# A change to a kernel

A Trainium2 kernel in raw Bass. Each change is traced through the code before it is run; then its result is given, and at the end why.

## The inputs

From the reference program:

~~~python
kernel_name = 'mk_conv_seq_d2_conv_nchw512_r4_d43c47'
~~~

The reference program's inputs, by name, type and shape:

~~~text
x: float32 [2, 128, 56, 56]
L0_conv_w_qs: float32 [128, 128]
L0_conv_b_qs: float32 [128]
L0_conv_w_vs: float32 [128, 128]
L0_conv_b_vs: float32 [128]
L0_conv_mix_w: float32 [2, 16]
L0_conv_w_out: float32 [128, 128]
L0_conv_bn_gamma: float32 [128]
L0_conv_bn_beta: float32 [128]
L1_conv_gamma: float32 [1, 128, 1, 1]
L1_conv_w_qkv: float32 [384, 128]
L1_conv_w_out: float32 [128, 128]
L1_conv_cpb_w0: float32 [32, 2]
L1_conv_cpb_b0: float32 [32]
L1_conv_cpb_w1: float32 [32, 32]
L1_conv_cpb_b1: float32 [32]
L1_conv_cpb_w2: float32 [8, 32]
L1_conv_cpb_b2: float32 [8]
~~~

## The kernel

This version passes the check below. Parts that the changes do not touch are left out, as marked.

~~~python
import numpy as np
import concourse.bass as bass
from concourse import mybir
from contextlib import ExitStack
F32, F16, BF16 = mybir.dt.float32, mybir.dt.float16, mybir.dt.bfloat16
ALU, ACT, AX = mybir.AluOpType, mybir.ActivationFunctionType, mybir.AxisListType
NB, C, H, W = 2, 128, 56, 56
N = H * W
HP = H // 2
NP = HP * HP
QB = 8 * W
UNITS = H // 8
QT = 2 * W
TILES = QB // QT
HD = 16
MAXROW = 48
D = 2 * H - 1
DR = D + 1
TROWS = 4
TC = TROWS * D
# ... lines 21 to 28 stand in the diff
C_ID, C_SEL, C_FLIP, C_ONE, C_QM, C_KM, C_MEAN, C_EPS, CW = 0, 128, 132, 188, 189, 191, 193, 321, 322
S_W0, S_W1, S_W2, S_B0, S_B1, S_B2, S_WQ, S_BQ, S_GBN, S_BETA, S_GLN, SW = (
    0, 64, 96, 128, 129, 130, 131, 259, 260, 261, 262, 263)
B_SUM, B_MEAN, B_LOG, B_TOP, B_EXP, B_DEN, B_GBN, BW = 0, 2, 4, 20, 28, 44, 52, 53
class Layer:
    def __init__(self, number, groups, key_tiles, key_rows, chunks, chunk):
# ... lines 35 to 42 stand in the diff
    eng.wait_ge(sem, count)
    eng.nop(nofuse=True).then_inc(sem, -count)
def build(nc, x, small, mixes, consts, wg0, wg1, out):
    ctx = ExitStack()
    with ctx:
        def sb(name, shape, dt=F32):
            return ctx.enter_context(nc.sbuf_tensor(name, shape, dt))
        def sem(name):
            return ctx.enter_context(nc.semaphore(name))
        xsrc = sb("xsrc", [C, N])
        xacc = sb("xacc", [C, NB * N])
        cst = sb("cst", [128, CW])
        sml = sb("sml", [128, SW])
        bar = sb("bar", [128, BW])
        pi = sb("pi", [128, 8])
        wg = sb("wg", [128, WG])
        wout = sb("wout", [128, C])
# ... lines 60 to 69 stand in the diff
        sums = sb("sums", [128, QB])
        scaled = sb("scaled", [128, QB])
# ... lines 72 to 78 stand in the diff
        pooled = early[:, 0:NP]
# ... lines 80 to 86 stand in the diff
        t_hi = nc.dram_tensor("t_hi", (8, DR * D), F16)
        t_lo = nc.dram_tensor("t_lo", (8, DR * D), F16)
        t_bf = nc.dram_tensor("t_bf", (8, DR * D), BF16)
        g_bias = nc.dram_tensor("g_bias", (8, QT, D * W), F16)
        g_max = nc.dram_tensor("g_max", (8, QT, (D - 1) * W), BF16)
        small_loaded, xacc_loaded, pos_made = sem("small_loaded"), sem("xacc_loaded"), sem("pos_made")
        pos_steps, logs_made = sem("pos_steps"), sem("logs_made")
        net_mm, net_act, net_dve = sem("net_mm"), sem("net_act"), sem("net_dve")
        table_made, table_stored, spread = sem("table_made"), sem("table_stored"), sem("spread")
        sums_of_x, pi_mm, pi_act, pi_dve = sem("sums_of_x"), sem("pi_mm"), sem("pi_act"), sem("pi_dve")
# ... lines 97 to 115 stand in the diff
        sel = cst[:, C_SEL:C_SEL + 4]
        mean = cst[:, C_MEAN:C_MEAN + 128]
        def key_chunks(ly):
            return (N // QB, QB) if ly.biased else (2, NP // 2)
        def key_columns(ly, p, n, rows):
            if ly.biased:
                return keys[rows, p, n * 512:(n + 1) * 512].rearrange("k (a c) -> k a c", c=64)[:, :, 0:W]
            return keys[rows, p, n * (NP // 2):(n + 1) * (NP // 2)]
        block = ctx.enter_context(nc.Block())
        @block.sync
        def _(sp):
# ... lines 127 to 132 left out
            for t, tab in ((t_hi, tab_hi), (t_lo, tab_lo), (t_bf, tab_bf)):
                for j in range(4):
                    dst = bass.AP(tensor=t, offset=j * TC, ap=[[DR * D, 8], [4 * TC, ROUNDS], [1, TC]])
                    src = tab[32 * j:32 * j + 8, :].rearrange("h (r c) -> h r c", c=TC)
                    sp.dma_start(dst, src).then_inc(table_stored, 16)
            def group_load(packed, g):
                settle(sp, group_free, 1)
                sp.dma_start(wg[:, :], packed[bass.ds(g, 1)].rearrange("g c n -> c (g n)")).then_inc(wg_loaded, 16)
            with nc.sync.Fori(0, NB) as b:
                settle(sp, group_free, 1)
                sp.dma_start(xsrc[:, :], x[bass.ds(b, 1)].rearrange("b c n -> c (b n)")).then_inc(xsrc_loaded, 16)
                sp.nop(nofuse=True).then_inc(group_free, 1)
# ... lines 145 to 165 stand in the diff
            sp.wait_ge(out_stored, NB * 16)
        @block.gpsimd
# ... lines 168 to 187 stand in the diff
            pe.wait_ge(small_loaded, 48)
            pe.wait_ge(pos_steps, 3)
            for r in range(ROUNDS):
# ... lines 191 to 199 left out
                for depth, w in ((1, S_W1), (2, S_W2)):
                    pe.wait_ge(net_dve, 2 * r + depth)
                    for j in range(4):
                        q = slice(32 * j, 32 * j + 32)
                        last = mm(P[q, depth, 0:TC], sml[q, w:w + 32], lots[q, 4 + depth, 0:TC], start=True, stop=True)
                    last.then_inc(net_mm, 1)
            pe.wait_ge(sums_of_x, 1)
            mm(P[:, 3, 0:2], sml[:, S_WQ:S_WQ + 128], bar[:, B_SUM:B_SUM + 2], start=True, stop=True).then_inc(pi_mm, 1)
            pe.wait_ge(pi_act, 1)
            for k in range(8):
# ... lines 210 to 311 stand in the diff
                        rows = W if ly.biased else QT
                        at = kt * QT + e * W
                        last = mm(P[64 * e:64 * e + rows, bank, 64 * slot:64 * slot + 64], src[:, at:at + rows],
# ... lines 315 to 322 stand in the diff
                for n in range(UNITS):
                    pe.wait_ge(ln_sq, n + 1)
                    mm(P[:, n, 0:QB], mean, lots[:, n, :], start=True, stop=True).then_inc(ln_var, 1)
                settle(pe, ln_sq, UNITS)
            def layer(ly):
                with nc.tensor.Fori(0, NB) as b:
                    if ly.biased:
                        layer_norm(b)
# ... lines 331 to 341 stand in the diff
            layer(L1)
        @block.scalar
        def _(act):
            A = nc.scalar.activation
            act.wait_ge(small_loaded, 48)
            act.wait_ge(pos_steps, 1)
            A(pos[:, 2, :], pos[:, 1, :], ACT.Ln, bias=1.0).then_inc(logs_made, 1)
# ... lines 349 to 353 left out
            for h in range(8):
                base = h * DR * D
                for half, t in enumerate((t_hi, t_lo)):
                    src = bass.AP(tensor=t, offset=base, ap=[[1, W], [D, D], [1, W]])
                    dst = bass.AP(tensor=g_bias, offset=(h * QT + half * W) * D * W, ap=[[D * W, W], [W, D], [1, W]])
                    act.dma_start(dst, src).then_inc(spread, 16)
                for a in range(2):
                    src = bass.AP(tensor=t_bf, offset=base + a * D, ap=[[1, W], [D, D - 1], [1, W]])
                    dst = bass.AP(tensor=g_max, offset=(h * QT + a * W) * (D - 1) * W,
                                  ap=[[(D - 1) * W, W], [W, D - 1], [1, W]])
                    act.dma_start(dst, src).then_inc(spread, 16)
            act.wait_ge(pi_mm, 1)
            A(bar[:, B_MEAN:B_MEAN + 2], P[:, 3, 0:2], ACT.Identity, bias=sml[:, S_BQ:S_BQ + 1], scale=1.0 / N)\
# ... lines 367 to 402 stand in the diff
                    A(lots[:, n, :], xsrc[:, n * QB:(n + 1) * QB], ACT.Square).then_inc(ln_sq, 1)
                settle(act, ln_cent, UNITS)
                for n in range(UNITS):
                    act.wait_ge(ln_var, n + 1)
                    A(lots[:, n, :], P[:, n, 0:QB], ACT.Sqrt, bias=cst[:, C_EPS:C_EPS + 1]).then_inc(ln_sd, 1)
                settle(act, ln_var, UNITS)
            def layer(ly):
                with nc.scalar.Fori(0, NB) as b:
                    if ly.biased:
# ... lines 412 to 422 stand in the diff
        def _(dve):
            V = nc.vector
            V.memset(P[:, 6, :], 0.0)
            V.memset(negmax[:, :, :, :], 0.0)
# ... lines 427 to 432 stand in the diff
                                   op0=ALU.mult, op1=ALU.max).then_inc(pos_steps, 1)
            V.tensor_scalar(pos[:, 3, :], pos[:, 0, :], 1.0, -1.0, ALU.min, ALU.max).then_inc(pos_steps, 1)
            dve.wait_ge(logs_made, 1)
            dve.wait_ge(pos_steps, 2)
            V.tensor_tensor(pos[:, 4, :], pos[:, 2, :], pos[:, 3, :], ALU.mult).then_inc(pos_steps, 1)
# ... lines 438 to 463 left out
            V.reciprocal(bar[:, B_TOP:B_TOP + 8], bar[:, B_DEN:B_DEN + 8]).then_inc(pi_dve, 1)
            dve.wait_ge(pi_dve, 6)
            V.tensor_tensor(pi[:, :], bar[:, B_EXP:B_EXP + 8], bar[:, B_TOP:B_TOP + 8], ALU.mult).then_inc(pi_dve, 1)
# ... lines 467 to 526 stand in the diff
                                       in1=cst[:, C_ONE:C_ONE + 1].broadcast_to([128, 2]), op0=ALU.mult, op1=ALU.add)
                if ly.biased:
                    V.tensor_copy(wout[:, :], wg[:, OW:OW + 128]).then_inc(wg_ready, 1)
                else:
                    V.tensor_tensor(wout[:, :], wg[:, OW:OW + 128], pi[:, bass.ds(2 * g + b, 1)].broadcast_to([128, 128]),
                                    ALU.mult).then_inc(wg_ready, 1)
                chunks, width = key_chunks(ly)
# ... lines 534 to 546 stand in the diff
                        rows = slice(64 * e, 64 * e + W) if ly.biased else slice(0, QT)
                        size = W if ly.biased else QT
                        last = V.tensor_tensor(
                            vals[rows, 7 * m:7 * m + 7, :, 0:HD],
                            P[rows, 4 + m, 0:448].rearrange("k (a s d) -> k a s d", s=4, d=HD),
                            wg[rows, BV:BV + 64].rearrange("k (s d) -> k s d", d=HD).unsqueeze(1)
# ... lines 553 to 558 stand in the diff
                px = pooled.rearrange("c (y x) -> c y x", x=HP)
                steps = [
                    lambda: V.tensor_tensor(tall, img[:, :, 0::2], img[:, :, 1::2], ALU.add),
                    lambda: V.tensor_tensor(tall[:, :, 1:HP], tall[:, :, 1:HP], img[:, :, 1:W - 2:2], ALU.add),
# ... lines 563 to 573 left out
            def layer_norm(b):
# ... lines 575 to 583 left out
                for n in range(UNITS):
                    dve.wait_ge(ln_own, n + 1)
                    cols = slice(n * QB, (n + 1) * QB)
                    last = V.scalar_tensor_tensor(out=xsrc[:, cols], in0=xsrc[:, cols], scalar=sml[:, S_GLN:S_GLN + 1],
                                                  in1=lots[:, n, :], op0=ALU.mult, op1=ALU.mult)
                last.then_inc(source_ready, 1)
                settle(dve, ln_own, UNITS)
            def layer(ly):
                with nc.vector.Fori(0, NB) as b:
                    if ly.biased:
                        layer_norm(b)
                    else:
# ... lines 596 to 614 stand in the diff
def kernel(**inputs):
    import numpy as _np
    import concourse.bacc as _bacc
# ... lines 618 to 691 left out
~~~

## The check

Each version is built for the chip and then run in the instruction-level simulator with its race detector on. The run must end, and the outputs must be finite and agree with the reference within bounds. A version can fail by a data race, a semaphore race, a deadlock, NaN or inf, wrong values, a read of memory that it has not written, or a refusal by the build. The simulator fills memory that was never written with NaN and refuses most reads of bytes that still belong to an earlier tile.

## Change 1, to the kernel above

~~~diff
--- before.py
+++ after.py
@@ -21,8 +21,8 @@
 ROUNDS = DR // (4 * TROWS)
 BROWS = H + 7
 MROWS = H + 6
-RING = 2
-SLOTS = 4
+HALVES = 4
+SPLIT = 31
 INV_BN = float(np.float32(1.0) / np.sqrt(np.float32(1.0 + 1e-5)))
 LN_EPS = 1e-5
 QW, KW, VW, OW, BV, BQ, BK, WG = 0, 256, 512, 576, 704, 768, 770, 772
@@ -35,8 +35,17 @@
         self.number, self.groups, self.key_tiles, self.key_rows = number, groups, key_tiles, key_rows
         self.chunks, self.chunk, self.biased = chunks, chunk, number == 1
         self.banks_of_values = key_tiles // 7
+        self.slots = 2 * key_tiles
         self.work = [(p, t, c) for p in range(2) for t in range(TILES) for c in range(chunks)]
-        self.upto = [len(self.work) * k // (key_tiles - 1) for k in range(key_tiles)]
+        self.upto = [min(len(self.work), -(-len(self.work) * (k + 1) // (self.slots - 2))) for k in range(self.slots)]
+    def ring(self, kt):
+        return 2 if self.key_tiles % 2 and kt == self.key_tiles - 1 else kt % 2
+    def values_before(self, kt, tail):
+        for back in range(1, self.key_tiles + 1):
+            if self.ring((kt - back) % self.key_tiles) == self.ring(kt):
+                break
+        before = kt - back
+        return before + 1 + tail if before >= 0 else (1 if before == -1 and tail else 0)
 L0 = Layer(0, 4, 7, QT, 2, NP // 2)
 L1 = Layer(1, 2, 28, 128, 7, QB)
 def settle(eng, sem, count):
@@ -60,10 +69,15 @@
         kbias = sb("kbias", [128, 2])
         keys = sb("keys", [128, 2, 28 * 128], F16)
         vals = sb("vals", [128, 28, 4, HD + 1])
-        qs = sb("qs", [128, 2, 2, QB], F16)
-        full = sb("full", [128, SLOTS, QB])
-        high = sb("high", [128, SLOTS, QB], F16)
-        probs = sb("probs", [128, RING, 4, QB])
+        q_next = sb("q_next", [128, 2, QB], F16)
+        q_one = sb("q_one", [128, 2, QB], F16)
+        q_kept = sb("q_kept", [128, 2, QB], F16)
+        q_two = sb("q_two", [128, 2, QB], F16)
+        high = sb("high", [128, HALVES, QB], F16)
+        eye16 = sb("eye16", [128, 128], F16)
+        less_q = sb("less_q", [128, 128], F16)
+        less_k = sb("less_k", [128, 128], F16)
+        probs = sb("probs", [128, 3, 4, QB])
         junk = sb("junk", [QT, 4, QB], BF16)
         maxes = sb("maxes", [QT, 2, TILES, 2, 7])
         negmax = sb("negmax", [QT, 2, TILES, 128])
@@ -72,7 +86,7 @@
         rden = sb("rden", [QT, TILES, 4])
         rwide = sb("rwide", [QT, TILES, 4, 32])
         flip = sb("flip", [QT, W], F16)
-        bstage = sb("bstage", [128, 2, 4, BROWS * W], F16)
+        bstage = sb("bstage", [128, 4, BROWS * W], F16)
         mstage = sb("mstage", [128, 2, 2, MROWS * W], BF16)
         P = ctx.enter_context(nc.psum_tensor("P", [128, 8, 512], F32))
         early = mstage[:, :, :, :].rearrange("p a s n -> p (a s n)").bitcast(F32)
@@ -80,7 +94,7 @@
         mix = early[:, 800:800 + 1024]
         pos = early[:, 1824:1824 + 5 * DR].rearrange("p (a n) -> p a n", n=DR)
         tall = early[:, 2400:2400 + H * HP].rearrange("p (y x) -> p y x", x=HP)
-        flat = bstage[:, :, :, :].rearrange("p a s n -> p (a s n)")
+        flat = bstage[:, :, :].rearrange("p s n -> p (s n)")
         tab_hi, tab_lo = flat[:, 0:ROUNDS * TC], flat[:, ROUNDS * TC:2 * ROUNDS * TC]
         tab_bf = flat[:, 2 * ROUNDS * TC:3 * ROUNDS * TC].bitcast(BF16)
         lots = probs[:, :, :, :].rearrange("p a s n -> p (a s) n")
@@ -97,19 +111,20 @@
         cleared, pool_steps = sem("cleared"), sem("pool_steps")
         xsrc_loaded, source_ready = sem("xsrc_loaded"), sem("source_ready")
         wg_loaded, wg_ready, group_free = sem("wg_loaded"), sem("wg_ready"), sem("group_free")
-        kproj, kfull, khigh = sem("kproj"), sem("kfull"), sem("khigh")
-        keys_even, keys_odd = sem("keys_even"), sem("keys_odd")
-        vproj, vals_made = sem("vproj"), sem("vals_made")
+        kproj, khigh, kmasked = sem("kproj"), sem("khigh"), sem("kmasked")
+        keys_made, vproj, vals_made = sem("keys_made"), sem("vproj"), sem("vals_made")
         ln_mean, ln_cent, ln_sq, ln_var, ln_sd, ln_own = (sem(n) for n in
             ("ln_mean", "ln_cent", "ln_sq", "ln_var", "ln_sd", "ln_own"))
-        qproj, qfull, qhigh, qs_made = sem("qproj"), sem("qfull"), sem("qhigh"), sem("qs_made")
-        scores_made, max_done = sem("scores_made"), sem("max_done")
-        neg_made, neg_turned, shifted = sem("neg_made"), sem("neg_turned"), sem("shifted")
+        qproj, qhigh, qmasked = sem("qproj"), sem("qhigh"), sem("qmasked")
+        q_first, q_both, q_handed = sem("q_first"), sem("q_both"), sem("q_handed")
+        scores_made, max_done, neg_made = sem("scores_made"), sem("max_done"), sem("neg_made")
+        neg_turned, shifted = sem("neg_turned"), sem("shifted")
         st_made, exp_done, pv_done, sums_made = sem("st_made"), sem("exp_done"), sem("pv_done"), sem("sums_made")
         den_made, rden_own = sem("den_made"), sem("rden_own")
         rden_made, rden_turned = sem("rden_made"), sem("rden_turned")
         scaled_made, yproj, added = sem("scaled_made"), sem("yproj"), sem("added")
-        bias_in, bias_free = [sem("bias_in0"), sem("bias_in1")], [sem("bias_free0"), sem("bias_free1")]
+        upper_in, upper_free = sem("upper_in"), sem("upper_free")
+        lower_in, lower_free = sem("lower_in"), sem("lower_free")
         mbias_in, mbias_free = [sem("mbias_in0"), sem("mbias_in1")], [sem("mbias_free0"), sem("mbias_free1")]
         all_added, out_stored = sem("all_added"), sem("out_stored")
         ident = cst[0:QT, C_ID:C_ID + QT]
@@ -145,21 +160,34 @@
                 with nc.sync.Fori(0, L0.groups) as g:
                     group_load(wg0, g)
             sp.wait_ge(spread, 8 * 4 * 16)
-            def stage(g, u, parity):
-                for p in range(2):
-                    settle(sp, mbias_free[p], 1)
-                    src = g_max[bass.ds(4 * g + 2 * p, 2), :, bass.ds(u * (8 * W), MROWS * W)]
-                    sp.dma_start(mstage[0:QT, p, :, :], src.rearrange("s p n -> p s n")).then_inc(mbias_in[p], 16)
-                settle(sp, bias_free[parity], 1)
-                src = g_bias[bass.ds(4 * g, 4), :, bass.ds(u * (8 * W), BROWS * W)]
-                sp.dma_start(bstage[0:QT, parity, :, :], src.rearrange("s p n -> p s n")).then_inc(bias_in[parity], 16)
+            def stage_max(g, u, p):
+                settle(sp, mbias_free[p], 1)
+                src = g_max[bass.ds(4 * g + 2 * p, 2), :, bass.ds(u * (8 * W), MROWS * W)]
+                sp.dma_start(mstage[0:QT, p, :, :], src.rearrange("s p n -> p s n")).then_inc(mbias_in[p], 16)
+            def stage_rows(g, u, lo, hi, free, arrived):
+                settle(sp, free, 1)
+                src = g_bias[bass.ds(4 * g, 4), :, bass.ds(u * (8 * W) + lo * W, (hi - lo) * W)]
+                sp.dma_start(bstage[0:QT, :, lo * W:hi * W], src.rearrange("s p n -> p s n")).then_inc(arrived, 16)
+            def stage_upper(g, u):
+                stage_rows(g, u, SPLIT, BROWS, upper_free, upper_in)
+            def stage_lower(g, u):
+                stage_rows(g, u, 0, SPLIT, lower_free, lower_in)
             with nc.sync.Fori(0, NB) as b:
                 with nc.sync.Fori(0, L1.groups) as g:
                     group_load(wg1, g)
-                    stage(g, 0, 0)
-                    with nc.sync.Fori(0, UNITS // 2) as v:
-                        stage(g, 2 * v + 1, 1)
-                        stage(g, 2 * v + 2, 0)
+                    stage_max(g, 0, 0)
+                    stage_max(g, 0, 1)
+                    stage_upper(g, 0)
+                    stage_lower(g, 0)
+                    stage_max(g, 1, 0)
+                    stage_max(g, 1, 1)
+                    with nc.sync.Fori(0, UNITS - 2) as a:
+                        stage_max(g, a + 2, 0)
+                        stage_upper(g, a + 1)
+                        stage_max(g, a + 2, 1)
+                        stage_lower(g, a + 1)
+                    stage_upper(g, UNITS - 1)
+                    stage_lower(g, UNITS - 1)
             sp.wait_ge(all_added, 1)
             for b in range(NB):
                 sp.dma_start(out[b], xacc[:, b * N:(b + 1) * N]).then_inc(out_stored, 16)
@@ -168,20 +196,6 @@
         def _(pool):
             nc.gpsimd.iota(pos[:, 0, :], pattern=[[1, DR]], base=-(H - 1), channel_multiplier=0,
                            allow_small_or_imprecise_dtypes=True).then_inc(pos_made, 1)
-            def highs(ready, done, count, width):
-                for i in range(count):
-                    pool.wait_ge(ready, i + 1)
-                    nc.gpsimd.tensor_copy(high[:, i % SLOTS, 0:width], full[:, i % SLOTS, 0:width]).then_inc(done, 1)
-                settle(pool, ready, count)
-            def layer(ly):
-                with nc.gpsimd.Fori(0, NB) as b:
-                    with nc.gpsimd.Fori(0, ly.groups) as g:
-                        chunks, width = key_chunks(ly)
-                        highs(kfull, khigh, 2 * chunks, width)
-                        with nc.gpsimd.Fori(0, UNITS) as u:
-                            highs(qfull, qhigh, 2, QB)
-            layer(L0)
-            layer(L1)
         @block.tensor
         def _(pe):
             mm = nc.tensor.matmul
@@ -210,102 +224,130 @@
                 last = mm(P[:, 4, 2 * k:2 * k + 2], mix[:, 128 * k:128 * k + 128], bar[:, B_MEAN:B_MEAN + 2],
                           start=True, stop=True)
             last.then_inc(pi_mm, 1)
-            def pass1(ly, parity, done, upto):
-                for i in range(done, upto):
+            def pass1(ly, lo, hi):
+                for i in range(lo, hi):
                     p, t, c = ly.work[i]
+                    if not i:
+                        settle(pe, q_handed, 1)
                     for r in range(2):
                         if i:
                             pe.wait_ge(max_done, 2 * i + r - 1)
-                        else:
-                            pe.wait_ge(qs_made, 2)
                         rows = slice(64 * r, 64 * r + MAXROW)
                         rhs = key_columns(ly, p, c, rows)
                         o = P[0:QT, 4 + r, 0:ly.chunk]
                         if ly.biased:
                             o = o.rearrange("q (a n) -> q a n", n=W)
-                        mm(o, qs[rows, parity, p, t * QT:(t + 1) * QT], rhs, start=True, stop=True).then_inc(scores_made, 1)
-            def pass2_scores(ly, parity, kt, p):
+                        mm(o, q_one[rows, p, t * QT:(t + 1) * QT], rhs, start=True, stop=True).then_inc(scores_made, 1)
+            def pass2_scores(ly, kt, p, tail):
                 kr = ly.key_rows
                 if kt:
                     pe.wait_ge(exp_done, 2 * kt - 1 + p)
+                elif tail:
+                    pe.wait_ge(exp_done, ly.slots - 1 + p)
                 for r in range(2):
                     rows = slice(64 * r, 64 * r + MAXROW + 1)
-                    last = mm(P[0:kr, 2 * p + r, 0:QB], keys[rows, p, kt * kr:(kt + 1) * kr], qs[rows, parity, p, :],
+                    last = mm(P[0:kr, 2 * p + r, 0:QB], keys[rows, p, kt * kr:(kt + 1) * kr], q_two[rows, p, :],
                               start=True, stop=not ly.biased, skip_group_check=True)
                 if ly.biased:
                     for r in range(2):
                         for e in range(2):
                             at = (H - 1 - 2 * kt - e) * W
                             last = mm(P[64 * e:64 * e + W, 2 * p + r, 0:QB], flip[:, :],
-                                      bstage[0:QT, parity, 2 * p + r, at:at + QB], start=False, stop=True,
+                                      bstage[0:QT, 2 * p + r, at:at + QB], start=False, stop=True,
                                       skip_group_check=True)
                 last.then_inc(st_made, 1)
-            def pass2_values(ly, kt):
+            def pass2_values(ly, kt, freed=None):
                 kr = ly.key_rows
-                pe.wait_ge(exp_done, 2 * kt + 2)
                 for s in range(4):
-                    last = mm(P[32 * s:32 * s + HD + 1, 6, 0:QB], vals[0:kr, kt, s, :], probs[0:kr, kt % RING, s, :],
+                    last = mm(P[32 * s:32 * s + HD + 1, 6, 0:QB], vals[0:kr, kt, s, :], probs[0:kr, ly.ring(kt), s, :],
                               start=(kt == 0), stop=(kt == ly.key_tiles - 1), skip_group_check=True)
+                    if s == 0 and freed is not None:
+                        last.then_inc(freed, 1)
                 last.then_inc(pv_done, 1)
-            def section(ly, unit, parity, first, second):
-                other = 1 - parity
-                if first:
-                    for p in range(2):
-                        mm(P[:, 4 + p, 0:QB], wg[:, QW + 128 * p:QW + 128 * p + 128], xsrc[:, bass.ds(unit * QB, QB)],
-                           start=True, stop=True).then_inc(qproj, 1)
-                done = 0
-                if second:
-                    if ly.biased:
-                        settle(pe, bias_in[other], 16)
-                    for kt in range(ly.key_tiles):
-                        lo, hi = (ly.upto[kt - 1], ly.upto[kt]) if first and kt else (0, 0)
-                        pass2_scores(ly, other, kt, 0)
-                        pass1(ly, parity, lo, (lo + hi) // 2)
-                        pass2_scores(ly, other, kt, 1)
-                        pass1(ly, parity, (lo + hi) // 2, hi)
-                        done = hi
+            def tail_values(ly):
+                settle(pe, exp_done, ly.slots)
+                pass2_values(ly, ly.key_tiles - 1, lower_free if ly.biased else None)
+            def denominators():
+                settle(pe, sums_made, 1)
+                for t in range(TILES):
+                    last = mm(P[0:QT, 7, 4 * t:4 * t + 4], sums[:, t * QT:(t + 1) * QT], sel, start=True, stop=True)
+                last.then_inc(den_made, 1)
+            def spread_reciprocals():
+                settle(pe, rden_made, 1)
+                for t in range(TILES):
+                    last = mm(P[:, 7, t * QT:(t + 1) * QT], rwide[:, t, :, :].rearrange("q s c -> q (s c)"),
+                              ident, start=True, stop=True)
+                last.then_inc(rden_turned, 1)
+            def project_out():
+                settle(pe, scaled_made, 1)
+                mm(P[:, 7, 0:QB], wout[:, :], scaled[:, :], start=True, stop=True).then_inc(yproj, 1)
+            def project_q(unit, p, bank, after=None):
+                if after is not None:
+                    settle(pe, after, 1)
+                mm(P[:, bank, 0:QB], wg[:, QW + 128 * p:QW + 128 * p + 128], xsrc[:, bass.ds(unit * QB, QB)],
+                   start=True, stop=False, skip_group_check=True).then_inc(qproj, 1)
+            def mask_q(p, bank):
+                settle(pe, qhigh, 1)
+                mm(P[:, bank, 0:QB], less_q[:, :], high[:, p, :], start=False, stop=True,
+                   skip_group_check=True).then_inc(qmasked, 1)
+            def turn_maxima(p, bank):
+                settle(pe, neg_made, 1)
+                mm(P[:, bank, 0:QB], eye16[:, :], q_kept[:, p, :], start=True, stop=False, skip_group_check=True)
+                for t in range(TILES):
+                    last = mm(P[:, bank, t * QT:(t + 1) * QT], negmax[:, p, t, :], ident, start=False, stop=True,
+                              skip_group_check=True)
+                last.then_inc(neg_turned, 1)
+            def section(ly, one, two, tail, query):
+                extra = {}
+                if tail:
+                    extra = {2: denominators, 3: spread_reciprocals, 4: project_out}
+                if query is not None:
+                    extra[5] = lambda: project_q(query, 0, 7, added if tail else None)
+                    extra[6] = lambda: mask_q(0, 7)
+                    extra[7] = lambda: project_q(query, 1, 7, q_first)
+                    extra[8] = lambda: mask_q(1, 7)
+                elif tail:
+                    extra[5] = lambda: settle(pe, added, 1)
+                for slot in range(ly.slots):
+                    kt, p = slot // 2, slot % 2
+                    if two:
+                        if ly.biased and slot == 0:
+                            settle(pe, upper_in, 16)
+                        if ly.biased and p == 0 and H - 2 - 2 * kt in (SPLIT - 1, SPLIT - 2):
+                            settle(pe, lower_in, 16)
+                        if kt == 0:
+                            settle(pe, shifted, 1)
+                        pass2_scores(ly, kt, p, tail)
+                    if one:
+                        pass1(ly, ly.upto[slot - 1] if slot else 0, ly.upto[slot])
+                        if slot == ly.slots - 1:
+                            settle(pe, max_done, 2 * len(ly.work))
+                    if slot in extra:
+                        extra[slot]()
+                    if one and slot >= ly.slots - 2:
+                        turn_maxima(p, 4 if p else 7 if two else 6)
+                    if two and p:
                         if kt:
-                            pass2_values(ly, kt - 1)
-                    pass2_values(ly, ly.key_tiles - 1)
-                    settle(pe, exp_done, 2 * ly.key_tiles)
-                if first:
-                    pass1(ly, parity, done, len(ly.work))
-                    settle(pe, qs_made, 2)
-                    settle(pe, neg_made, 1)
-                    settle(pe, max_done, 2 * len(ly.work))
-                    for p in range(2):
-                        for t in range(TILES):
-                            last = mm(P[:, 4 + p, t * QT:(t + 1) * QT], negmax[:, p, t, :], ident, start=True, stop=True)
-                            if ly.biased and (p, t) == (0, 0):
-                                last.then_inc(mbias_free[1], 1)
-                        last.then_inc(neg_turned, 1)
-                if second:
-                    settle(pe, sums_made, 1)
-                    for t in range(TILES):
-                        last = mm(P[0:QT, 7, 4 * t:4 * t + 4], sums[:, t * QT:(t + 1) * QT], sel, start=True, stop=True)
-                        if ly.biased and t == 0:
-                            last.then_inc(bias_free[other], 1)
-                    last.then_inc(den_made, 1)
-                    settle(pe, rden_made, 1)
-                    for t in range(TILES):
-                        last = mm(P[:, 7, t * QT:(t + 1) * QT], rwide[:, t, :, :].rearrange("q s c -> q (s c)"),
-                                  ident, start=True, stop=True)
-                    last.then_inc(rden_turned, 1)
-                    settle(pe, scaled_made, 1)
-                    mm(P[:, 7, 0:QB], wout[:, :], scaled[:, :], start=True, stop=True).then_inc(yproj, 1)
-                if first:
-                    settle(pe, shifted, 2)
-                if second:
-                    settle(pe, added, 1)
+                            past = ly.biased and H - 1 - 2 * kt in (SPLIT - 7, SPLIT - 6)
+                            pass2_values(ly, kt - 1, upper_free if past else None)
+                        elif tail:
+                            tail_values(ly)
             def group(ly, src):
                 settle(pe, wg_ready, 1)
                 chunks, width = key_chunks(ly)
-                for n in range(chunks):
-                    if n >= 2:
-                        pe.wait_ge(keys_odd, n - 1)
-                    for p in range(2):
-                        mm(P[:, (2 * n + p) % 4, 0:width], wg[:, KW + 128 * p:KW + 128 * p + 128],
-                           src[:, n * width:(n + 1) * width], start=True, stop=True).then_inc(kproj, 1)
+                for i in range(2 * chunks + 2):
+                    if i < 2 * chunks:
+                        n, p = i // 2, i % 2
+                        if i >= 4:
+                            pe.wait_ge(keys_made, i - 3)
+                        mm(P[:, i % 4, 0:width], wg[:, KW + 128 * p:KW + 128 * p + 128],
+                           src[:, n * width:(n + 1) * width], start=True, stop=False, skip_group_check=True)\
+                            .then_inc(kproj, 1)
+                    if i >= 2:
+                        pe.wait_ge(khigh, i - 1)
+                        mm(P[:, (i - 2) % 4, 0:width], less_k[:, :], high[:, (i - 2) % HALVES, 0:width],
+                           start=False, stop=True, skip_group_check=True).then_inc(kmasked, 1)
+                settle(pe, khigh, 2 * chunks)
                 for kt in range(ly.key_tiles):
                     bank, slot = 4 + kt // 7, kt % 7
                     for e in range(2 if ly.biased else 1):
@@ -315,8 +357,13 @@
                                   wg[:, VW:VW + 64], start=True, stop=True)
                     if slot == 6:
                         last.then_inc(vproj, 1)
-                settle(pe, keys_odd, chunks)
+                settle(pe, keys_made, 2 * chunks)
+                for p in range(2):
+                    project_q(0, p, 2 + p)
+                for p in range(2):
+                    mask_q(p, 2 + p)
                 settle(pe, vals_made, ly.banks_of_values)
+                settle(pe, q_first, 1)
             def layer_norm(b):
                 for n in range(UNITS):
                     mm(P[:, n, 0:QB], mean, xacc[:, bass.ds(b * N + n * QB, QB)], start=True, stop=True).then_inc(ln_mean, 1)
@@ -331,11 +378,17 @@
                     settle(pe, source_ready, 1)
                     with nc.tensor.Fori(0, ly.groups) as g:
                         group(ly, xsrc if ly.biased else pooled)
-                        section(ly, 0, 0, True, False)
-                        with nc.tensor.Fori(0, UNITS // 2) as v:
-                            section(ly, 2 * v + 1, 1, True, True)
-                            section(ly, 2 * v + 2, 0, True, True)
-                        section(ly, UNITS, 1, False, True)
+                        section(ly, True, False, False, 1)
+                        section(ly, True, True, False, 2)
+                        with nc.tensor.Fori(1, UNITS - 2) as a:
+                            section(ly, True, True, True, a + 2)
+                        section(ly, True, True, True, None)
+                        section(ly, False, True, True, None)
+                        tail_values(ly)
+                        denominators()
+                        spread_reciprocals()
+                        project_out()
+                        settle(pe, added, 1)
             pe.wait_ge(cleared, 1)
             layer(L0)
             pe.wait_ge(cleared, 2)
@@ -367,36 +420,54 @@
                 .then_inc(pi_act, 1)
             act.wait_ge(pi_dve, 4)
             A(bar[:, B_EXP:B_EXP + 16], bar[:, B_LOG:B_LOG + 16], ACT.Exp).then_inc(pi_act, 1)
-            def section(ly, first, second):
+            def copy_sums(nth):
+                act.wait_ge(pv_done, nth)
+                A(sums[:, :], P[:, 6, 0:QB], ACT.Copy).then_inc(sums_made, 1)
+            def high_q(p, bank):
+                settle(act, qproj, 1)
+                A(high[:, p, :], P[:, bank, 0:QB], ACT.Identity, bias=wg[:, BQ + p:BQ + p + 1]).then_inc(qhigh, 1)
+            def stack_q(p, bank):
+                settle(act, qmasked, 1)
+                A(q_next[:, p, :], P[:, bank, 0:QB], ACT.Identity, bias=wg[:, BQ + p:BQ + p + 1])\
+                    .then_inc(q_both if p else q_first, 1)
+            def shift(p, bank):
+                settle(act, neg_turned, 1)
+                A(q_two[:, p, :], P[:, bank, 0:QB], ACT.Copy).then_inc(shifted, 1)
+            def section(ly, one, two, tail, query):
                 kr = ly.key_rows
-                if first:
-                    for p in range(2):
-                        act.wait_ge(qproj, p + 1)
-                        A(full[:, p, :], P[:, 4 + p, 0:QB], ACT.Identity, bias=wg[:, BQ + p:BQ + p + 1]).then_inc(qfull, 1)
-                    settle(act, qproj, 2)
-                if second:
-                    for kt in range(ly.key_tiles):
-                        for p in range(2):
-                            act.wait_ge(st_made, 2 * kt + p + 1)
-                            if kt >= RING and p == 0:
-                                act.wait_ge(pv_done, kt - RING + 1)
-                            A(probs[0:kr, kt % RING, 2 * p:2 * p + 2, :], P[0:kr, 2 * p:2 * p + 2, 0:QB],
-                              ACT.Exp).then_inc(exp_done, 1)
-                    settle(act, st_made, 2 * ly.key_tiles)
-                    settle(act, pv_done, ly.key_tiles)
-                    A(sums[:, :], P[:, 6, 0:QB], ACT.Copy).then_inc(sums_made, 1)
+                for slot in range(ly.slots):
+                    kt, p = slot // 2, slot % 2
+                    if one and slot >= ly.slots - 2:
+                        shift(p, 4 if p else 7 if two else 6)
+                    if two:
+                        act.wait_ge(st_made, slot + 1)
+                        before = ly.values_before(kt, tail)
+                        if before and p == 0:
+                            act.wait_ge(pv_done, before)
+                        A(probs[0:kr, ly.ring(kt), 2 * p:2 * p + 2, :], P[0:kr, 2 * p:2 * p + 2, 0:QB],
+                          ACT.Exp).then_inc(exp_done, 1)
+                    if tail and slot == 1:
+                        copy_sums(1)
+                    if query:
+                        if slot in (5, 7):
+                            high_q(slot // 2 - 2, 7)
+                        if slot in (6, 8):
+                            stack_q(slot // 2 - 3, 7)
+                if two:
+                    settle(act, st_made, ly.slots)
+                    settle(act, pv_done, ly.key_tiles - 1 + tail)
             def group(ly):
                 chunks, width = key_chunks(ly)
-                for n in range(chunks):
-                    if n >= 2:
-                        act.wait_ge(keys_even, n)
-                    for p in range(2):
-                        i = 2 * n + p
-                        act.wait_ge(kproj, i + 1)
-                        A(full[:, i % SLOTS, 0:width], P[:, i % 4, 0:width], ACT.Identity, bias=kbias[:, p:p + 1],
-                          scale=HD ** -0.5).then_inc(kfull, 1)
+                for i in range(2 * chunks):
+                    p = i % 2
+                    act.wait_ge(kproj, i + 1)
+                    A(high[:, i % HALVES, 0:width], P[:, i % 4, 0:width], ACT.Identity, bias=kbias[:, p:p + 1],
+                      scale=HD ** -0.5).then_inc(khigh, 1)
                 settle(act, kproj, 2 * chunks)
-                settle(act, keys_even, chunks)
+                for p in range(2):
+                    high_q(p, 2 + p)
+                for p in range(2):
+                    stack_q(p, 2 + p)
             def layer_norm():
                 for n in range(UNITS):
                     act.wait_ge(ln_cent, n + 1)
@@ -412,11 +483,14 @@
                         layer_norm()
                     with nc.scalar.Fori(0, ly.groups) as g:
                         group(ly)
-                        section(ly, True, False)
-                        with nc.scalar.Fori(0, UNITS // 2) as v:
-                            section(ly, True, True)
-                            section(ly, True, True)
-                        section(ly, False, True)
+                        section(ly, True, False, False, True)
+                        section(ly, True, True, False, True)
+                        with nc.scalar.Fori(1, UNITS - 2) as a:
+                            section(ly, True, True, True, True)
+                        section(ly, True, True, True, False)
+                        section(ly, False, True, True, False)
+                        copy_sums(1)
+                        settle(act, pv_done, 1)
             layer(L0)
             layer(L1)
         @block.vector
@@ -427,6 +501,7 @@
             V.memset(vals[:, :, :, :], 1.0).then_inc(cleared, 1)
             dve.wait_ge(small_loaded, 48)
             V.tensor_copy(flip[:, :], cst[0:QT, C_FLIP:C_FLIP + W])
+            V.tensor_copy(eye16[:, :], cst[:, C_ID:C_ID + 128])
             V.tensor_scalar(bar[:, B_GBN:B_GBN + 1], sml[:, S_GBN:S_GBN + 1], INV_BN, None, ALU.mult)
             dve.wait_ge(pos_made, 1)
             V.scalar_tensor_tensor(out=pos[:, 1, :], in0=pos[:, 0, :], scalar=-1.0, in1=pos[:, 0, :],
@@ -467,60 +542,65 @@
             V.tensor_scalar(xacc[:, :], xacc[:, :], sml[:, S_BETA:S_BETA + 1], None, ALU.add).then_inc(pi_dve, 1)
             dve.wait_ge(pi_dve, 8)
             dve.nop(nofuse=True).then_inc(group_free, 1)
-            def section(ly, at, parity, first, second):
-                if first:
-                    for p in range(2):
-                        dve.wait_ge(qhigh, p + 1)
-                        V.scalar_tensor_tensor(out=qs[:, parity, p, :], in0=high[:, p, :],
-                                               scalar=cst[:, C_QM + ly.number:C_QM + ly.number + 1],
-                                               in1=full[:, p, :], op0=ALU.mult, op1=ALU.add).then_inc(qs_made, 1)
-                    settle(dve, qhigh, 2)
-                    for i, (p, t, c) in enumerate(ly.work):
-                        if ly.biased and (t, c) == (0, 0):
-                            settle(dve, mbias_in[p], 16)
-                        for r in range(2):
-                            n = 2 * i + r
-                            dve.wait_ge(scores_made, n + 1)
-                            top = maxes[:, p, t, r, c:c + 1]
-                            if ly.biased:
-                                end = (2 * t + H - 1 - 8 * c) * W + W - 1
-                                bias = mstage[0:QT, p, r, end:end - QB:-1] if end >= QB else mstage[0:QT, p, r, end::-1]
-                                V.tensor_tensor_reduce(out=junk[:, n % 4, :], in0=P[0:QT, 4 + r, 0:QB], in1=bias,
-                                                       scale=1.0, scalar=-3.0e38, op0=ALU.add, op1=ALU.max,
-                                                       accum_out=top).then_inc(max_done, 1)
-                            else:
-                                V.tensor_reduce(out=top, in_=P[0:QT, 4 + r, 0:ly.chunk], op=ALU.max, axis=AX.X)\
-                                    .then_inc(max_done, 1)
-                        if (t, c) == (TILES - 1, ly.chunks - 1):
-                            dve.wait_ge(max_done, 2 * i + 2)
-                            last = V.tensor_reduce(out=negmax[:, p, :, MAXROW::64], in_=maxes[:, p, :, :, 0:ly.chunks],
-                                                   op=ALU.max, axis=AX.X, negate=True)
-                            if p:
-                                last.then_inc(neg_made, 1)
-                            elif ly.biased:
-                                last.then_inc(mbias_free[0], 1)
-                    settle(dve, scores_made, 2 * len(ly.work))
-                    for p in range(2):
-                        dve.wait_ge(neg_turned, p + 1)
-                        V.tensor_tensor(qs[:, parity, p, :], P[:, 4 + p, 0:QB], qs[:, parity, p, :], ALU.add)\
-                            .then_inc(shifted, 1)
-                    settle(dve, neg_turned, 2)
-                if second:
-                    settle(dve, den_made, 1)
-                    V.reciprocal(rden[:, :, :], P[0:QT, 7, 0:4 * TILES].rearrange("q (t s) -> q t s", s=4))\
-                        .then_inc(rden_own, 1)
-                    settle(dve, rden_own, 1)
-                    V.tensor_copy(rwide[:, :, :, :], rden[:, :, :].unsqueeze(3).broadcast_to([QT, TILES, 4, 32]))\
-                        .then_inc(rden_made, 1)
-                    settle(dve, rden_turned, 1)
-                    V.tensor_tensor(scaled[:, :], P[:, 7, 0:QB], sums[:, :], ALU.mult).then_inc(scaled_made, 1)
-                    settle(dve, yproj, 1)
-                    acc = xacc[:, bass.ds(at, QB)]
-                    if ly.biased:
-                        V.tensor_tensor(acc, P[:, 7, 0:QB], acc, ALU.add).then_inc(added, 1)
-                    else:
-                        V.scalar_tensor_tensor(out=acc, in0=P[:, 7, 0:QB], scalar=bar[:, B_GBN:B_GBN + 1], in1=acc,
-                                               op0=ALU.mult, op1=ALU.add).then_inc(added, 1)
+            def reciprocals():
+                settle(dve, den_made, 1)
+                V.reciprocal(rden[:, :, :], P[0:QT, 7, 0:4 * TILES].rearrange("q (t s) -> q t s", s=4)).then_inc(rden_own, 1)
+                settle(dve, rden_own, 1)
+                V.tensor_copy(rwide[:, :, :, :], rden[:, :, :].unsqueeze(3).broadcast_to([QT, TILES, 4, 32]))\
+                    .then_inc(rden_made, 1)
+            def normalise():
+                settle(dve, rden_turned, 1)
+                V.tensor_tensor(scaled[:, :], P[:, 7, 0:QB], sums[:, :], ALU.mult).then_inc(scaled_made, 1)
+            def add_up(ly, at):
+                settle(dve, yproj, 1)
+                acc = xacc[:, bass.ds(at, QB)]
+                if ly.biased:
+                    V.tensor_tensor(acc, P[:, 7, 0:QB], acc, ALU.add).then_inc(added, 1)
+                else:
+                    V.scalar_tensor_tensor(out=acc, in0=P[:, 7, 0:QB], scalar=bar[:, B_GBN:B_GBN + 1], in1=acc,
+                                           op0=ALU.mult, op1=ALU.add).then_inc(added, 1)
+            def hand_queries():
+                settle(dve, q_both, 1)
+                V.tensor_copy(q_one[:, :, :], q_next[:, :, :]).then_inc(q_handed, 1)
+            def pass1(ly, lo, hi, query):
+                for i in range(lo, hi):
+                    p, t, c = ly.work[i]
+                    if ly.biased and (t, c) == (0, 0):
+                        settle(dve, mbias_in[p], 16)
+                    for r in range(2):
+                        n = 2 * i + r
+                        dve.wait_ge(scores_made, n + 1)
+                        top = maxes[:, p, t, r, c:c + 1]
+                        if ly.biased:
+                            end = (2 * t + H - 1 - 8 * c) * W + W - 1
+                            bias = mstage[0:QT, p, r, end:end - QB:-1] if end >= QB else mstage[0:QT, p, r, end::-1]
+                            V.tensor_tensor_reduce(out=junk[:, n % 4, :], in0=P[0:QT, 4 + r, 0:QB], in1=bias,
+                                                   scale=1.0, scalar=-3.0e38, op0=ALU.add, op1=ALU.max,
+                                                   accum_out=top).then_inc(max_done, 1)
+                        else:
+                            V.tensor_reduce(out=top, in_=P[0:QT, 4 + r, 0:ly.chunk], op=ALU.max, axis=AX.X)\
+                                .then_inc(max_done, 1)
+                    if (t, c) == (TILES - 1, ly.chunks - 1):
+                        kept = V.tensor_copy(q_kept[:, p, :], q_one[:, p, :])
+                        if ly.biased:
+                            kept.then_inc(mbias_free[p], 1)
+                        dve.wait_ge(max_done, 2 * i + 2)
+                        V.tensor_reduce(out=negmax[:, p, :, MAXROW::64], in_=maxes[:, p, :, :, 0:ly.chunks],
+                                        op=ALU.max, axis=AX.X, negate=True).then_inc(neg_made, 1)
+                        if p:
+                            settle(dve, scores_made, 2 * len(ly.work))
+                            if query:
+                                hand_queries()
+            def section(ly, at, one, two, tail, query):
+                for slot in range(ly.slots):
+                    if one:
+                        pass1(ly, ly.upto[slot - 1] if slot else 0, ly.upto[slot], query)
+                    if tail and slot == 2:
+                        reciprocals()
+                    if tail and slot == 3:
+                        normalise()
+                    if tail and slot == 4:
+                        add_up(ly, at)
             def group(ly, b, g):
                 settle(dve, wg_loaded, 16)
                 V.scalar_tensor_tensor(out=kbias[:, :], in0=wg[:, BK:BK + 2], scalar=HD ** -0.5,
@@ -534,13 +614,12 @@
                 for n in range(chunks):
                     for p in range(2):
                         i = 2 * n + p
-                        dve.wait_ge(khigh, i + 1)
-                        o, h, f = key_columns(ly, p, n, slice(0, 128)), high[:, i % SLOTS, 0:width], full[:, i % SLOTS, 0:width]
+                        dve.wait_ge(kmasked, i + 1)
+                        o, f = key_columns(ly, p, n, slice(0, 128)), P[:, i % 4, 0:width]
                         if ly.biased:
-                            h, f = h.rearrange("k (a c) -> k a c", c=W), f.rearrange("k (a c) -> k a c", c=W)
-                        V.scalar_tensor_tensor(out=o, in0=h, scalar=cst[:, C_KM + ly.number:C_KM + ly.number + 1], in1=f,
-                                               op0=ALU.mult, op1=ALU.add).then_inc(keys_odd if p else keys_even, 1)
-                settle(dve, khigh, 2 * chunks)
+                            f = f.rearrange("k (a c) -> k a c", c=W)
+                        V.tensor_scalar(o, f, HD ** -0.5, kbias[:, p:p + 1], ALU.mult, ALU.add).then_inc(keys_made, 1)
+                settle(dve, kmasked, 2 * chunks)
                 for m in range(ly.banks_of_values):
                     dve.wait_ge(vproj, m + 1)
                     for e in range(2 if ly.biased else 1):
@@ -553,6 +632,12 @@
                             .broadcast_to([size, 7, 4, HD]), ALU.add)
                     last.then_inc(vals_made, 1)
                 settle(dve, vproj, ly.banks_of_values)
+                hand_queries()
+            def masks(ly):
+                V.tensor_scalar(less_q[:, :], cst[:, C_ID:C_ID + 128], cst[:, C_QM + ly.number:C_QM + ly.number + 1],
+                                None, ALU.mult)
+                V.tensor_scalar(less_k[:, :], cst[:, C_ID:C_ID + 128], cst[:, C_KM + ly.number:C_KM + ly.number + 1],
+                                HD ** 0.5, ALU.mult, ALU.mult)
             def pool_source():
                 settle(dve, xsrc_loaded, 16)
                 img = xsrc[:, :].rearrange("c (y x) -> c y x", x=W)
@@ -596,19 +681,25 @@
                         pool_source()
                     with nc.vector.Fori(0, ly.groups) as g:
                         group(ly, b, g)
-                        section(ly, 0, 0, True, False)
-                        with nc.vector.Fori(0, UNITS // 2) as v:
-                            section(ly, b * N + v * (2 * QB), 1, True, True)
-                            section(ly, b * N + v * (2 * QB) + QB, 0, True, True)
-                        section(ly, b * N + (UNITS - 1) * QB, 1, False, True)
+                        section(ly, None, True, False, False, True)
+                        section(ly, None, True, True, False, True)
+                        with nc.vector.Fori(1, UNITS - 2) as a:
+                            section(ly, b * N + (a - 1) * QB, True, True, True, True)
+                        section(ly, b * N + (UNITS - 3) * QB, True, True, True, False)
+                        section(ly, b * N + (UNITS - 2) * QB, False, True, True, False)
+                        reciprocals()
+                        normalise()
+                        add_up(ly, b * N + (UNITS - 1) * QB)
                         dve.drain().then_inc(group_free, 1)
+            masks(L0)
             layer(L0)
+            masks(L1)
             V.memset(keys[:, :, :], 0.0)
             V.memset(vals[:, :, :, :], 0.0).then_inc(ln_own, 1)
             settle(dve, ln_own, 1)
             V.memset(vals[0:W, :, :, HD:HD + 1], 1.0)
             V.memset(vals[64:64 + W, :, :, HD:HD + 1], 1.0).then_inc(cleared, 1)
-            for s in (*mbias_free, *bias_free):
+            for s in (*mbias_free, upper_free, lower_free):
                 dve.nop(nofuse=True).then_inc(s, 1)
             layer(L1)
             dve.drain().then_inc(all_added, 1)
~~~

### Trace

1. Hunks in order.
   - Constants: `RING`/`SLOTS` become `HALVES = 4`, `SPLIT = 31`.
   - `Layer`: `slots`, a new `upto`, `ring`, `values_before`.
   - SBUF: `qs` and `full` go; `q_next`, `q_one`, `q_kept`, `q_two`, `eye16`, `less_q`, `less_k` come; `probs` gets 3 rings; `bstage` is halved.
   - Semaphores: the key, query and bias-staging sets are renamed or split.
   - SP: bias rows are staged as upper and lower parts.
   - GpSimd: the `highs` copies go.
   - PE: the residual is accumulated in PSUM, a tail is carried into the next section, and bank 7 is reused.
   - ACT: it writes `q_next`, `q_two`, `high`.
   - DVE: `hand_queries`, `q_kept`, a per-slot `pass1`, `masks`, a new section order.

2. Space and views. `bstage` falls from 56448 to 28224 bytes per partition. `probs` grows by 7168, the query buffers by 3584 net, the three small matrices by 768, and `full` gives back 7168. The total falls. The tables need 3 * 7 * 444 = 9324 halves of `flat`, which now has 4 * 63 * 56 = 14112. `lots` has 12 rows and rows 0 to 6 are used. These fit.

3. Keys, L1 (14 items). For i = 4, `pe.wait_ge(keys_made, 1)` frees bank 0. At i = 2 the residual of item 0 goes to bank 0 after `khigh` ≥ 1. Could ACT overwrite `high[0]` at item 4 too early? It waits `kproj` ≥ 5, which follows `keys_made` ≥ 1, which follows `kmasked` ≥ 1. Ordered. Arithmetic: P + 4·KM·high, times 1/4, plus `kbias`, equals the old full + KM·high. A synchronised read of a partial sum is allowed by the Trainium skill's PSUM page.

4. Probability ring. For L1, kt = 1 with a tail gives back = 2, before = -1, so the wait is for `pv_done` ≥ 1, the tail tile 27 in ring 1. For kt = 2 it is 1 + tail. For L0, tile 6 sits alone in ring 2 and kt = 0 finds tile 4 of the previous section, covered by the section-end settle (27 + tail for L1, 6 + tail for L0). Sound.

5. `pass2_values` lost its `exp_done` wait. At slot 2kt + 1, `pass2_scores(ly, kt, 1, ...)` already waited for 2kt, which is both exps of kt - 1. The removed wait is covered.

6. Bias rows. Tile kt reads rows from 54 - 2kt to 62 - 2kt. Row 30 is first met at kt = 12, where 54 - 24 = 30 triggers the settle of `lower_in`. Row 31 is last met at kt = 15, and `upper_free` rides on `pass2_values(14)`, issued after both kt = 15 scores. `lower_free` comes with the tail. SP loads lower(a+1) after the next section's slot 1, before kt = 12 needs it. No cycle there.

7. Query hand-over. `q_handed` is raised by `group`, by section 1, by section 2 and by the four loop trips: 7, against 7 `pass1` sections. `q_next` is rewritten at slot 6, after PE settled `q_handed` in slot 0. `q_two` half p is overwritten only after `neg_turned`, which PE raises after its last score with that half. Output columns run (a - 1)·QB, then units 4, 5, 6. The counts and the output columns are consistent.

8. Bank 7 in a tail section: denominators, reciprocals and projection at slots 2, 3, 4, then `added` is settled before `project_q`. The later `turn_maxima(0, 7)` follows score waits on exps issued after `stack_q(1, 7)`. No collision seen.

9. `max_done` has two waiters. DVE raises it, PE waits on it and clears it, and DVE also waits on it: `dve.wait_ge(max_done, 2 * i + 2)` before the `negmax` reduction. The old code cleared it on PE after `settle(pe, neg_made, 1)`, and the old single `neg_made` came from the p = 1 reduction, behind DVE's last wait. Does the new code keep that order?

10. New PE lines: at slot `ly.slots - 1`, `settle(pe, max_done, 2 * len(ly.work))`, then later in the same slot `turn_maxima(p, ...)`, which settles `neg_made` for p = 1. At slot `ly.slots - 2`, `turn_maxima(0, ...)` settles `neg_made` once, and the p = 0 reduction meets it.
    L0, first section: 16 works, `upto[11]` = 16, so all scores are issued by slot 11. Slot 12 consumes the p = 0 `neg_made`, raised after work 7. Slot 13 waits `max_done` ≥ 32 and subtracts 32.

11. DVE at work 15: the last `tensor_reduce` raises `max_done` to 32; then `kept = V.tensor_copy(q_kept[:, 1, :], ...)`; then `dve.wait_ge(max_done, 32)`; then the reduction raising `neg_made`. From the 32nd increment, PE's subtraction and DVE's wait are both free to go. Between them stands no semaphore: `q_handed` and the second `neg_made` come after DVE's wait, and PE needs neither before its clear.

12. Consequence. If PE's `nop` lands first, `max_done` is 0 and DVE waits for 32 for ever, while PE stops in `turn_maxima(1, 4)` waiting for `neg_made`. The copy placed before the wait widens the window, and in the first section PE has nothing else to do. If DVE's wait is met first, the values are right. The same pair recurs in every section holding pass 1, with 112 in place of 32 for L1.

13. Among the other counters that are cleared by one while a further increment is in flight are `qproj`, `neg_turned`, `shifted`, `st_made` and `exp_done`. Each has one producer in order and one consumer that both waits and clears, so the sums remain determinate. They are weaker suspicions than `max_done`, whose clear and wait sit on different engines.

14. Weighing. Numbers, shapes, space, staging and ring reuse hold. The fault met first is the clear of `max_done` by PE, unordered with DVE's own wait, in the first L0 section. It exists on every schedule as an unordered pair; the hang is the outcome on schedules where the clear wins. With the race detector on, a semaphore race is the expected report, a deadlock the next candidate.

Verdict before the run: it fails with a semaphore race (chance of passing: 6 in 100).

### Result

The version failed with a semaphore race.

~~~text
SemaphoreRace: PE (I-506) decrements semaphore 141:max_done from 32 to 0 and is not ordered after DVE (I-5803)'s wait for it >= 32, which this update can make false again: on hardware the wait may pass before that, after it, or never.
~~~

## Why change 1 failed

Another version passed the same check. Against the failing version (the hunks that bear on the fault; 6 others are left out):

~~~diff
--- before.py
+++ after.py
@@ -315,17 +316,19 @@
                             settle(pe, upper_in, 16)
                         if ly.biased and p == 0 and H - 2 - 2 * kt in (SPLIT - 1, SPLIT - 2):
                             settle(pe, lower_in, 16)
-                        if kt == 0:
+                        if slot == 0:
                             settle(pe, shifted, 1)
                         pass2_scores(ly, kt, p, tail)
+                        if slot == 0:
+                            settle(pe, shifted, 1)
                     if one:
                         pass1(ly, ly.upto[slot - 1] if slot else 0, ly.upto[slot])
-                        if slot == ly.slots - 1:
-                            settle(pe, max_done, 2 * len(ly.work))
                     if slot in extra:
                         extra[slot]()
                     if one and slot >= ly.slots - 2:
                         turn_maxima(p, 4 if p else 7 if two else 6)
+                        if p:
+                            settle(pe, max_done, 2 * len(ly.work))
                     if two and p:
                         if kt:
                             past = ly.biased and H - 1 - 2 * kt in (SPLIT - 7, SPLIT - 6)
~~~

The fault is where PE clears `max_done`. DVE raises `max_done` to 32 with its last `tensor_reduce` in an L0 section (16 works, two increments each), and DVE itself then waits for it: `dve.wait_ge(max_done, 2 * i + 2)` with i = 15 is 32. PE reaches `settle(pe, max_done, 2 * len(ly.work))`, also 32, as soon as the count is there, and subtracts 32. Nothing orders that subtraction after DVE's wait, which is the pair the message names: 32 to 0 on PE against the wait for >= 32 on DVE.

In the kernel before the change, PE settled `neg_made` before it cleared `max_done`. `neg_made` came from the reduction behind DVE's last wait, so it protected the clear. The change put the clear ahead of `turn_maxima(1, ...)`, which settles that `neg_made`.

The repair takes the clear out of the slot's `if one` block and puts it after `turn_maxima`, under `if p:`. PE then clears only after DVE's wait has passed. That orders the pair, so it cures the fault.

The rule comes from the message: a clear must be ordered after every wait it can make false. By the code, a chip could hang: if the clear lands first, DVE waits for 32 while PE waits for `neg_made` from DVE. No hang was run.

The trace in hindsight. Steps 9 to 12 decided it: they found that PE's clear and DVE's wait for 32 sit on different engines with no semaphore between them, and that the old `neg_made` order was gone. The recount agrees: 16 works give 32 in L0, 56 works give 112 in L1.

The result settles the `max_done` doubt. It does not settle step 13's suspicions: the message names neither `shifted` nor `exp_done`. The passing version rearranges `shifted` so that both counts are settled around slot 0; whether the failing form would have been reported is not run. The hang of step 12 is likewise not run.

To carry over. When a change moves the clear of a semaphore that another engine also waits on, check that something raised behind that engine's last wait still comes before the clear.
